# A change to a kernel

A Trainium2 kernel in Tile for eight cores. Each change is traced through the code before it is run; then its result is given, and at the end why.

## The inputs

From the reference program:

~~~python
kernel_name = 'mk_cond_seq_d1_seqx_r2_45b632'
~~~

The reference program's inputs, by name, type and shape, before any split over the cores:

~~~text
x: bfloat16 [2, 2048, 512]
cond_1024: bfloat16 [2, 512]
L0_cond_Wqkv: bfloat16 [512, 1536]
L0_cond_Wproj: bfloat16 [512, 512]
L0_cond_bproj: bfloat16 [512]
L0_cond_W1: bfloat16 [512, 2048]
L0_cond_b1: bfloat16 [2048]
L0_cond_W2: bfloat16 [2048, 512]
L0_cond_b2: bfloat16 [512]
L0_cond_g1: bfloat16 [512]
L0_cond_be1: bfloat16 [512]
L0_cond_g2: bfloat16 [512]
L0_cond_be2: bfloat16 [512]
L0_cond_Wada: bfloat16 [512, 3072]
L0_cond_bada: bfloat16 [3072]
~~~

## The kernel

This version passes the check below.

~~~python
from contextlib import ExitStack
import concourse.bass as bass
from concourse import mybir
from concourse.kernels.custom_comms.operand import DstId, remote_transfer
from concourse.libnrt import TRN2_NUM_CORES_PER_NODE, PhysicalAddress, get_dma_mask_from_physical, logical_to_physical_core_id
BF = mybir.dt.bfloat16
F32 = mybir.dt.float32
I32 = mybir.dt.int32
ALU = mybir.AluOpType
ACTF = mybir.ActivationFunctionType
ENG = mybir.EngineType
GROUPS = [list(range(8))]
D = 512
T = 2048
SCALE = 32.0 ** -0.5
NP = 6
ROW_SUM = (1e-26, 1e30)
def input_shard_spec():
    return {"x": (None, None, None)}
def gather_plan(node_parity):
    phys = [logical_to_physical_core_id(lg, node_parity, trn_type="TRN2") for lg in range(TRN2_NUM_CORES_PER_NODE)]
    plan = {}
    for lg, ph in enumerate(phys):
        root = phys[lg - lg % 8]
        plan[ph] = (lg % 8, root, get_dma_mask_from_physical(ph, root))
    arrivals = {}
    for rank, root, mask in plan.values():
        arrivals[root] = arrivals.get(root, 0) + bin(mask).count("1")
    return plan, arrivals
LAT = 0.2
class Model:
    def __init__(self, **start):
        self.t = start
        self.bank_free = [0.0, 0.0]
        self.bank_open = [False, False]
        self.tasks = []
    def op(self, eng, dur, ready=0.0):
        self.t[eng] = max(self.t[eng], ready) + dur
        return self.t[eng] + LAT
    def pe(self, n, cols, ready=0.0):
        return self.op("PE", n * (cols / 2073 + 0.016), ready)
    def bank(self, n=2):
        free = [f for f, o in zip(self.bank_free[:n], self.bank_open) if not o]
        return min(free) if free else None
    def take(self, n=2):
        i = min((f, -i, i) for i, (f, o) in enumerate(zip(self.bank_free[:n], self.bank_open)) if not o)[2]
        self.bank_open[i] = True
        return i
    def give(self, i, at):
        self.bank_open[i] = False
        self.bank_free[i] = at
    def add(self, rank, gen):
        task = [rank, gen, next(gen, None)]
        if task[2]:
            self.tasks.append(task)
            self.tasks.sort(key=lambda e: e[0])
    def advance(self, task):
        task[2] = next(task[1], None)
        if task[2] is None:
            self.tasks.remove(task)
    def has_work(self):
        for task in self.tasks:
            r = task[2][0]()
            if task[0] >= 10 and task[2][1] and r is not None and r <= self.t["PE"] + 0.5:
                return True
        return False
    def run(self, warm_up, hurry, until=lambda: False):
        while self.tasks and not until():
            now = self.t["PE"]
            pick, later, near = None, None, None
            limit = hurry()
            for task in self.tasks:
                ready, cost, eng = task[2]
                r = ready()
                if r is None:
                    continue
                if cost == 0:
                    if r <= now + 0.1 and (eng is None or self.t[eng] <= now + 0.3):
                        pick = task
                        break
                elif r <= now + 0.05:
                    if task[0] < 10 or limit is None or now + cost <= limit:
                        pick = task
                        break
                    near = near or task
                    continue
                if later is None or r < later[0]:
                    later = (r, task)
            if pick is None:
                if later is None and near is None:
                    raise RuntimeError("the schedule is stuck")
                if later is None:
                    pick = near
                else:
                    idle = min(later[0] - now - 0.1, 0.6)
                    if idle > 0.35:
                        warm_up(int(idle / 0.27))
                        self.t["PE"] = now + 0.27 * int(idle / 0.27)
                        continue
                    pick = later[1]
            self.advance(pick)
def kernel(tc, ins, outs):
    nc = tc.nc
    x, cond = ins["x"], ins["cond_1024"]
    Wqkv, Wproj, bproj = ins["L0_cond_Wqkv"], ins["L0_cond_Wproj"], ins["L0_cond_bproj"]
    W1, b1, W2, b2 = ins["L0_cond_W1"], ins["L0_cond_b1"], ins["L0_cond_W2"], ins["L0_cond_b2"]
    g1, be1, g2, be2 = ins["L0_cond_g1"], ins["L0_cond_be1"], ins["L0_cond_g2"], ins["L0_cond_be2"]
    Wada, bada = ins["L0_cond_Wada"], ins["L0_cond_bada"]
    out = outs[0]
    pid = nc.partition_id()
    bsel = nc.snap(nc.s_assert_within(pid >> 2, 0, 1))
    hg = nc.snap(nc.s_assert_within(pid & 3, 0, 3))
    with ExitStack() as es:
        cst = es.enter_context(tc.sbuf_pool(name="cst", bufs=1))
        wk = es.enter_context(tc.sbuf_pool(name="wk", bufs=2))
        ppool = es.enter_context(tc.sbuf_pool(name="pp", bufs=NP))
        ps_av = es.enter_context(tc.psum_pool(name="ps_av", bufs=1))
        ps_g = es.enter_context(tc.psum_pool(name="ps_g", bufs=1))
        M = Model(PE=22.5, ACT=22.0, DVE=23.5, POOL=23.5)
        n_g = [0]
        def g_tile(shape, dtype, name, i=None):
            if i is None:
                n_g[0] += 1
                i = n_g[0] % 2
            if i > 1:
                t = spare[i // 2 - 1][:, i % 2, :]
                return t if len(shape) == 2 else t.rearrange("p (a b) -> p a b", a=shape[1])
            return ps_g.tile(shape, dtype, name=name, tag=f"g{i}")
        spare = []
        rows = cst.tile([24, 128], BF, name="rows")
        r4 = lambda ap: ap.rearrange("(k c) -> k c", c=128)
        xb = cst.tile([128, 16, D], BF, name="xb")
        xv = x.rearrange("b (n p) f -> b p n f", p=128)[bass.ds(bsel, 1)].rearrange("b p n f -> (b p) n f")
        wada = cst.tile([128, 4, 1024], BF, name="wada", tag="early")
        wadb = cst.tile([128, 4, 2048], BF, name="wadb", tag="big")
        wadav = Wada.rearrange("(k p) n -> p k n", p=128)
        wq = cst.tile([128, 4, 3, 128], BF, name="wq")
        wqv = Wqkv.rearrange("(k p) (j h c) -> p k j h c", p=128, j=3, c=128)
        nc.sync.dma_start(out=xb[:, 0:4, :], in_=xv[:, 0:4, :])
        nc.sync.dma_start(out=wada[:, :, 0:512], in_=wadav[:, :, 0:512])
        nc.scalar.dma_start(out=rows[0:8, :], in_=cond.rearrange("b (k c) -> (b k) c", c=128))
        nc.scalar.dma_start(out=rows[8:16, :], in_=r4(bada[0:1024]))
        nc.scalar.dma_start(out=rows[16:20, :], in_=r4(g1))
        nc.scalar.dma_start(out=rows[20:24, :], in_=r4(be1))
        nc.scalar.preload_act_table_set("natural_log_exp_and_others")
        nc.sync.dma_start(out=wada[:, :, 512:1024], in_=wadav[:, :, 512:1024])
        for j in (1, 0, 2):
            nc.sync.dma_start(out=wq[:, :, j, :], in_=wqv[:, :, j, bass.ds(hg, 1), :].rearrange("p k h c -> p k (h c)"))
        nc.sync.dma_start(out=xb[:, 4:8, :], in_=xv[:, 4:8, :])
        for c in range(2, 4):
            nc.sync.dma_start(out=xb[:, 4 * c:4 * c + 4, :], in_=xv[:, 4 * c:4 * c + 4, :])
        nc.sync.dma_start(out=wadb[:], in_=wadav[:, :, 1024:3072])
        b1r = cst.tile([16, 128], BF, name="b1r")
        nc.sync.dma_start(out=b1r[:], in_=r4(b1))
        vecs = cst.tile([128, 8, D], BF, name="vecs")
        nc.sync.dma_start(out=vecs[:, 0:4, :], in_=bada[1024:3072].rearrange("(o n f) -> o n f", o=1, f=D).broadcast_to([128, 4, D]))
        for i, v in enumerate((bproj, b2, g2, be2)):
            nc.sync.dma_start(out=vecs[:, 4 + i, :], in_=v.rearrange("(o f) -> o f", o=1).broadcast_to([128, D]))
        xr = cst.tile([128, 4, D], BF, name="xr")
        for b in range(2):
            src = x[b].rearrange("(q s a) f -> s a q f", q=4, s=8)[bass.ds(pid, 1)].rearrange("s a q f -> (s a) q f")
            nc.sync.dma_start(out=xr[64 * b:64 * b + 64], in_=src)
        wp = cst.tile([128, 4, D], BF, name="wp")
        nc.sync.dma_start(out=wp[:], in_=Wproj.rearrange("(k p) n -> p k n", p=128))
        w1 = cst.tile([128, 4, 2048], BF, name="w1")
        w2 = cst.tile([128, 16, D], BF, name="w2")
        ident = cst.tile([128, 128], BF, name="ident")
        nc.gpsimd.memset(ident[:], 0.0)
        nc.gpsimd.affine_select(out=ident[:], in_=ident[:], pattern=[[-1, 128]], compare_op=ALU.not_equal, fill=1.0, base=0, channel_multiplier=1)
        cap = cst.tile([128, 4, 128], BF, name="cap")
        nc.gpsimd.memset(cap[:], 3e38)
        nc.gpsimd.affine_select(out=cap[:], in_=cap[:], pattern=[[0, 4], [1, 128]], compare_op=ALU.is_ge, fill=0.0, base=0, channel_multiplier=-1)
        vv = cst.tile([128, 16, 4, 33], BF, name="vv")
        nc.gpsimd.memset(vv[:, :, :, 32:33], 1.0)
        epsc = cst.tile([128, 1], F32, name="epsc")
        nc.vector.memset(epsc[:], 1e-5)
        ones = cst.tile([128, 1], BF, name="ones")
        nc.vector.memset(ones[:], 1.0)
        mhalf = cst.tile([128, 4], F32, name="mhalf")
        nc.gpsimd.memset(mhalf[:], -0.5)
        zero = cst.tile([128, 512], BF, name="zero")
        nc.vector.memset(zero[:], 0.0)
        es.enter_context(tc.manual_schedule(engines={ENG.PE, ENG.Activation, ENG.DVE, ENG.Pool, ENG.SP}))
        def warm_up(n):
            free = M.bank()
            if free is None:
                return
            i = M.take()
            M.give(i, free)
            warm = g_tile([128, 512], F32, "warm", i)
            for _ in range(n):
                nc.tensor.matmul(warm[:], lhsT=zero[:, 0:128], rhs=zero[:], start=True, stop=True)
        def ln_stats(src, st):
            for i, t in enumerate(src):
                nc.vector.bn_stats(st[0][:, i, :], t)
            for i, t in enumerate(src):
                nc.vector.bn_aggr(st[1][:, i, :], st[0][:, i, :])
        def ln_rstd(st, act=False):
            if act:
                nc.scalar.activation(st[2][:], st[1][:, :, 1], ACTF.Ln, bias=epsc[:])
                nc.scalar.activation(st[2][:], st[2][:], ACTF.Exp, scale=-0.5)
                return
            nc.gpsimd.tensor_scalar(st[2][:], st[1][:, :, 1], 1e-5, None, op0=ALU.add)
            nc.gpsimd.tensor_tensor(st[2][:], st[2][:], mhalf[:, 0:st[2].shape[1]], ALU.pow)
        def ln_shift(st):
            nc.vector.scalar_tensor_tensor(st[3][:], st[1][:, :, 0], -1.0, st[2][:], ALU.mult, ALU.mult)
        def ln_tiles(n):
            return [wk.tile([128, n, 6], F32, name=f"st{n}"), wk.tile([128, n, 2], F32, name=f"mv{n}"),
                    wk.tile([128, n], F32, name=f"rs{n}"), wk.tile([128, n], F32, name=f"nm{n}")]
        def normalise(c, st, tiles):
            for i in tiles:
                nc.vector.tensor_scalar(xb[:, 4 * c + i, :], xb[:, 4 * c + i, :], st[2][:, i:i + 1], st[3][:, i:i + 1], op0=ALU.mult, op1=ALU.add)
        def part(st, lo, hi):
            return [t[:, lo:hi] for t in st]
        qT = cst.tile([128, T], BF, name="qT")
        kT = cst.tile([128, T], BF, name="kT")
        warm_up(4)
        tp = g_tile([128, 24], BF, "tp")
        nc.tensor.transpose(tp[:], rows[:], ident[0:24, 0:24])
        warm_up(9)
        cols = cst.tile([128, 24], F32, name="cols")
        nc.vector.tensor_copy(cols[:], tp[:])
        sgm = cst.tile([128, 8], F32, name="sgm")
        nc.vector.tensor_scalar(sgm[:], cols[:, 0:8], -80.0, None, op0=ALU.max)
        nc.scalar.activation(sgm[:], sgm[:], ACTF.Exp, scale=-1.0)
        nc.vector.tensor_scalar(sgm[:], sgm[:], 1.0, None, op0=ALU.add)
        nc.vector.reciprocal(sgm[:], sgm[:])
        sil = cst.tile([128, 2, 4], BF, name="sil")
        nc.vector.tensor_tensor(sil[:].rearrange("p b k -> p (b k)"), cols[:, 0:8], sgm[:], ALU.mult)
        st0 = ln_tiles(4)
        for lo in (0, 2):
            ln_stats([xb[:, lo + i, :] for i in range(2)], part(st0, lo, lo + 2))
            ln_rstd(part(st0, lo, lo + 2), act=True)
        for lo in (0, 2):
            ln_shift(part(st0, lo, lo + 2))
            normalise(0, st0, (lo,))
            i = lo + 1
            nc.scalar.activation(xb[:, i, :], xb[:, i, :], ACTF.Identity, scale=st0[2][:, i:i + 1], bias=st0[3][:, i:i + 1])
        mps = g_tile([128, 8, 2], F32, "mps")
        for ct in range(8):
            for k in range(4):
                nc.tensor.matmul(mps[:, ct, :], lhsT=wada[:, k, 128 * ct:128 * ct + 128], rhs=sil[:, :, k], start=(k == 0), stop=(k == 3))
        moda = cst.tile([128, 8], F32, name="moda")
        nc.vector.tensor_tensor(moda[:], mps[:, :, bass.ds(bsel, 1)].rearrange("p c o -> p (c o)"), cols[:, 8:16], ALU.add)
        G1 = cst.tile([128, 4], F32, name="G1")
        S1 = cst.tile([128, 4], F32, name="S1")
        nc.vector.scalar_tensor_tensor(G1[:], moda[:, 4:8], 1.0, cols[:, 16:20], ALU.add, ALU.mult)
        nc.vector.scalar_tensor_tensor(S1[:], moda[:, 4:8], 1.0, cols[:, 20:24], ALU.add, ALU.mult)
        nc.vector.tensor_tensor(S1[:], S1[:], moda[:, 0:4], ALU.add)
        xmT0 = wk.tile([128, 4, 512], BF, name="xmT")
        def modulate(c, dst, ct, t_ps):
            if c < 2 and ct % 2:
                nc.scalar.activation(dst, t_ps, ACTF.Identity, scale=G1[:, ct:ct + 1], bias=S1[:, ct:ct + 1])
            else:
                nc.vector.tensor_scalar(dst, t_ps, G1[:, ct:ct + 1], S1[:, ct:ct + 1], op0=ALU.mult, op1=ALU.add)
        with tc.psum_pool(name="ps_t", bufs=1) as ps_t:
            t4 = [ps_t.tile([128, 512], BF, name=f"t4{ct}") for ct in range(4)]
            for i in range(4):
                for ct in range(4):
                    nc.tensor.transpose(t4[ct][:, 128 * i:128 * i + 128], xb[:, i, 128 * ct:128 * ct + 128], ident[:])
            for ct in range(4):
                modulate(0, xmT0[:, ct, :], ct, t4[ct][:])
        ps_s = es.enter_context(tc.psum_pool(name="ps_s", bufs=1))
        pk = g_tile([128, 512], F32, "pk")
        pq = g_tile([128, 512], F32, "pq")
        for k in range(4):
            nc.tensor.matmul(pk[:], lhsT=wq[:, k, 1, :], rhs=xmT0[:, k, :], start=(k == 0), stop=(k == 3))
            nc.tensor.matmul(pq[:], lhsT=wq[:, k, 0, :], rhs=xmT0[:, k, :], start=(k == 0), stop=(k == 3))
        st1 = ln_tiles(4)
        ln_stats([xb[:, 4 + i, :] for i in range(2)], part(st1, 0, 2))
        nc.scalar.activation(kT[:, 0:512], pk[:], ACTF.Copy)
        nc.vector.tensor_copy(qT[:, 0:512], pq[:])
        ln_rstd(part(st1, 0, 2), act=True)
        ln_stats([xb[:, 6 + i, :] for i in range(2)], part(st1, 2, 4))
        ln_shift(part(st1, 0, 2))
        normalise(1, st1, (0, 1))
        at = {}
        def when(*keys):
            def ready():
                return max((at[k] for k in keys), default=0.0) if all(k in at for k in keys) else None
            return ready
        def with_bank(*keys):
            def ready():
                r, f = when(*keys)(), M.bank()
                return None if r is None or f is None else max(r, f)
            return ready
        def any_bank(*keys):
            def ready():
                r, f = when(*keys)(), M.bank(6)
                return None if r is None or f is None else max(r, f)
            return ready
        def now():
            return 0.0
        at["loaded"] = 0.0
        def v_proj(c, xmT):
            yield with_bank(("xm", c)), 0.26, None
            g = M.take()
            p = g_tile([128, 4, 128], F32, "v_ps", g)
            for i in range(4):
                if i:
                    yield now, 0.26, None
                for k in range(4):
                    nc.tensor.matmul(p[:, i, :], lhsT=xmT[:, k, 128 * i:128 * i + 128], rhs=wq[:, k, 2, :], start=(k == 0), stop=(k == 3))
                e = M.pe(4, 128)
            nc.vector.tensor_copy(vv[:, 4 * c:4 * c + 4, :, 0:32], p[:].rearrange("p t (h d) -> p t h d", h=4))
            at["v", c] = M.op("DVE", 0.6, e)
            M.give(g, at["v", c])
        def prep(c, arrival):
            at["x", c] = arrival
            st = ln_tiles(4)
            for lo in (0, 2):
                for i in (lo, lo + 1):
                    yield when(("x", c), ("n", 1) if c == 2 else ("q", 2)), 0, "DVE"
                    nc.vector.bn_stats(st[0][:, i, :], xb[:, 4 * c + i, :])
                    M.op("DVE", 0.6)
                for i in (lo, lo + 1):
                    nc.vector.bn_aggr(st[1][:, i, :], st[0][:, i, :])
                e = M.op("DVE", 0.2)
            ln_rstd(st)
            at["rstd", c] = M.op("POOL", 1.1, e)
            yield when(("rstd", c)), 0, "DVE"
            ln_shift(st)
            e = M.op("DVE", 0.2)
            for i in range(4):
                eng, name, dur = (nc.vector, "DVE", 0.33)
                eng.tensor_scalar(xb[:, 4 * c + i, :], xb[:, 4 * c + i, :], st[2][:, i:i + 1], st[3][:, i:i + 1], op0=ALU.mult, op1=ALU.add)
                e = M.op(name, dur, e)
            at["n", c] = e
        silr = cst.tile([128, 4, 2, 64], BF, name="silr")
        def prep1():
            yield now, 0, None
            ln_rstd(part(st1, 2, 4), act=True)
            e = M.op("ACT", 0.5)
            at["rstd", 1] = e
            yield when(("rstd", 1)), 0, None
            ln_shift(part(st1, 2, 4))
            normalise(1, st1, (2, 3))
            at["n", 1] = M.op("DVE", 0.8, e)
            nc.vector.tensor_copy(silr[:], sil[:].rearrange("p b (k o) -> p k b o", o=1).to_broadcast([128, 4, 2, 64]))
            M.op("DVE", 0.35)
        def evacuate(dst, src, e):
            if M.t["ACT"] < M.t["DVE"]:
                nc.scalar.activation(dst, src, ACTF.Copy)
                return M.op("ACT", 0.5, e)
            nc.vector.tensor_copy(dst, src)
            return M.op("DVE", 0.6, e)
        def qkv(c):
            xmT = None
            for cc in (0, 2):
                yield with_bank(("n", c)), 0.26, None
                if xmT is None:
                    xmT = wk.tile([128, 4, 512], BF, name="xmT")
                g = M.take()
                t_ps = g_tile([128, 2, 512], BF, "t_ps2", g)
                for ct in (cc, cc + 1):
                    if ct > cc:
                        yield now, 0.26, None
                    for i in range(4):
                        nc.tensor.transpose(t_ps[:, ct - cc, 128 * i:128 * i + 128], xb[:, 4 * c + i, 128 * ct:128 * ct + 128], ident[:])
                    e = M.pe(4, 128)
                for ct in (cc, cc + 1):
                    modulate(c, xmT[:, ct, :], ct, t_ps[:, ct - cc, :])
                    e = M.op("ACT" if c < 2 and ct % 2 else "DVE", 0.66 if c < 2 and ct % 2 else 0.46, e)
                M.give(g, e)
            at["xm", c] = e
            for j, dst in ((1, kT), (0, qT)):
                yield with_bank(("xm", c)), 0.26, None
                g = M.take()
                p = g_tile([128, 512], F32, "qk_ps", g)
                for k in range(4):
                    if k:
                        yield now, 0.26, None
                    nc.tensor.matmul(p[:], lhsT=wq[:, k, j, :], rhs=xmT[:, k, :], start=(k == 0), stop=(k == 3))
                    e = M.pe(1, 512)
                e = evacuate(dst[:, 512 * c:512 * c + 512], p[:], e)
                M.give(g, e)
            at["q", c] = e
            yield from v_proj(c, xmT)
        plans = [gather_plan(0), gather_plan(1)]
        n_arms = TRN2_NUM_CORES_PER_NODE if plans[0] == plans[1] else 4 * TRN2_NUM_CORES_PER_NODE
        mod = {}
        def token_mods():
            at["wadb"] = 33.0
            m = []
            for i in range(4):
                yield with_bank("wadb", ("q", 2)), 0.26, None
                g = M.take()
                p = g_tile([128, 512], F32, "m_ps", g)
                for k in range(4):
                    if k:
                        yield now, 0.26, None
                    nc.tensor.matmul(p[:], lhsT=silr[:, k].rearrange("p b o -> p (b o)"), rhs=wadb[:, k, 512 * i:512 * i + 512], start=(k == 0), stop=(k == 3))
                    e = M.pe(1, 512)
                t = cst.tile([128, 512], F32 if i != 1 else BF, name=f"mt{i}")
                nc.vector.tensor_tensor(t[:], p[:], vecs[:, i, :], ALU.add)
                e = M.op("DVE", 0.6, e)
                M.give(g, e)
                m.append(t)
            yield with_bank(), 0.1, None
            g = M.take()
            tb = g_tile([128, 16], BF, "tb", g)
            nc.tensor.transpose(tb[:], b1r[:], ident[0:16, 0:16])
            nc.vector.tensor_copy(b1c[:], tb[:])
            M.give(g, M.op("DVE", 0.1, M.pe(1, 16)))
            gta, shm, scm, gtm = m
            G2 = cst.tile([128, 512], BF, name="G2")
            S2 = cst.tile([128, 512], BF, name="S2")
            gb = cst.tile([128, 512], F32, name="gb")
            gb2 = cst.tile([128, 512], F32, name="gb2")
            xg = cst.tile([128, 4, 512], F32, name="xg", tag="early")
            nc.gpsimd.tensor_tensor(gb[:], gta[:], vecs[:, 4, :], ALU.mult)
            nc.gpsimd.tensor_tensor(xg[:, 0, :], xr[:, 0, :], gb[:], ALU.add)
            at["xg"] = M.op("POOL", 2.3, e)
            yield now, 0, "DVE"
            nc.vector.scalar_tensor_tensor(G2[:], scm[:], 1.0, vecs[:, 6, :], ALU.add, ALU.mult)
            M.op("DVE", 0.6)
            yield now, 0, "DVE"
            nc.vector.scalar_tensor_tensor(S2[:], scm[:], 1.0, vecs[:, 7, :], ALU.add, ALU.mult)
            M.op("DVE", 0.6)
            yield now, 0, "DVE"
            nc.vector.tensor_tensor(S2[:], S2[:], shm[:], ALU.add)
            at["mods"] = max(M.op("DVE", 0.35), at["xg"])
            nc.gpsimd.tensor_tensor(gb2[:], gtm[:], vecs[:, 5, :], ALU.mult)
            for q in range(1, 4):
                nc.gpsimd.tensor_tensor(xg[:, q, :], xr[:, q, :], gb[:], ALU.add)
            M.op("POOL", 4.4)
            mod.update(gta=gta, gtm=gtm, G2=G2, S2=S2, xg=xg, gb2=gb2)
        b1c = cst.tile([128, 16], F32, name="b1c")
        oins, ch = {}, {}
        def proj(qb):
            yield with_bank("mods", ("o", qb), ("xn", qb - 1)), 0.5, None
            oin = oins[qb]
            g = M.take()
            t_ps = g_tile([128, 8, 64], BF, "t_ps", g)
            for r in range(8):
                nc.tensor.transpose(t_ps[:, r, :], oin[:, r, :], ident[0:64, 0:64])
            e = M.pe(8, 128)
            oT = wk.tile([128, 4, 2, 64], BF, name="oT", bufs=3)
            nc.vector.tensor_copy(oT[:], t_ps[:].rearrange("p (b h) a -> p h b a", b=2))
            e = M.op("DVE", 0.4, e)
            M.give(g, e)
            at["oT", qb] = e
            yield any_bank(("oT", qb)), 0.26, None
            g = M.take(6)
            p = g_tile([128, 512], F32, "pr_ps", g)
            for h in range(4):
                if h:
                    yield now, 0.26, None
                nc.tensor.matmul(p[:], lhsT=oT[:, h].rearrange("p b a -> p (b a)"), rhs=wp[:, h, :], start=(h == 0), stop=(h == 3))
                e = M.pe(1, 512)
            x2 = wk.tile([128, 512], F32, name="x2")
            nc.vector.tensor_tensor(x2[:], p[:], mod["gta"][:], ALU.mult)
            e = M.op("DVE", 0.6, e)
            M.give(g, e)
            nc.vector.tensor_tensor(x2[:], x2[:], mod["xg"][:, qb, :], ALU.add)
            st = ln_tiles(1)
            ln_stats([x2[:]], st)
            e = M.op("DVE", 1.5)
            ln_rstd(st)
            x2b = wk.tile([128, 512], F32, name="x2b", bufs=4)
            nc.gpsimd.tensor_tensor(x2b[:], x2[:], mod["gb2"][:], ALU.add)
            at["rs2", qb] = M.op("POOL", 1.0, e)
            M.op("POOL", 1.1)
            yield when(("rs2", qb)), 0, None
            ln_shift(st)
            xn = wk.tile([128, 512], BF, name="xn2", bufs=3)
            nc.vector.tensor_scalar(xn[:], x2[:], st[2][:], st[3][:], op0=ALU.mult, op1=ALU.add)
            nc.vector.tensor_tensor(xn[:], xn[:], mod["G2"][:], ALU.mult)
            nc.vector.tensor_tensor(xn[:], xn[:], mod["S2"][:], ALU.add)
            at["xn", qb] = M.op("DVE", 1.4, at["rs2", qb])
            ch[qb] = dict(xn=xn, x2b=x2b)
            yield with_bank(("xn", qb)), 0.3, None
            g = M.take()
            t_ps = g_tile([128, 4, 128], BF, "t_ps", g)
            for ct in range(4):
                nc.tensor.transpose(t_ps[:, ct, :], xn[:, 128 * ct:128 * ct + 128], ident[:])
            e = M.pe(4, 128)
            xT = wk.tile([128, 4, 128], BF, name="xT", bufs=4)
            nc.vector.tensor_copy(xT[:], t_ps[:])
            at["xT", qb] = M.op("DVE", 0.35, e)
            M.give(g, at["xT", qb])
            ch[qb]["xT"] = xT
        hs = []
        def w1_part(qb, half, g4):
            xT = ch[qb]["xT"]
            g = M.take(6)
            hp = g_tile([128, 4, 128], F32, "h_ps", g)
            for i in range(4):
                if i:
                    yield now, 0.26, None
                ht = 4 * g4 + i
                for k in range(4):
                    nc.tensor.matmul(hp[:, i, :], lhsT=w1[:, k, 128 * ht:128 * ht + 128], rhs=xT[:, k, :], start=(k == 0), stop=(k == 3))
                e = M.pe(4, 128)
            if half is None:
                for i in range(4):
                    ht = 4 * g4 + i
                    nc.scalar.activation(hT[:, 3, ht, :], hp[:, i, :], ACTF.Gelu, bias=b1c[:, ht:ht + 1])
                e = M.op("ACT", 1.0, e)
                at["h", qb, g4] = e
            else:
                bias = b1c[:, 4 * g4:4 * g4 + 4].rearrange("p (g o) -> p g o", o=1).to_broadcast([128, 4, 128])
                nc.vector.tensor_tensor(hs[0][:, half, 4 * g4:4 * g4 + 4, :], hp[:], bias, ALU.add)
                e = M.op("DVE", 0.6, e)
            M.give(g, e)
            return e
        def ffn1(qb, half):
            for g4 in range(4):
                yield any_bank(("xT", qb), "w1"), 0.26, None
                if not hs:
                    hs.append(cst.tile([128, 3, 16, 128], F32, name="hs", tag="big"))
                e = yield from w1_part(qb, half, g4)
            at["hs", qb] = e
        def send(qb, ps):
            n = len(ps)
            w = D // n
            Y = (xb[:, 0:8, :], xb[:, 8:16, :], vecs[:], xb[:, 0:8, :])[qb]
            ov = [out[b].rearrange("(q s a) f -> q a s f", q=4, s=8)[qb] for b in range(2)]
            with tc.collective(replica_groups=GROUPS, shared_outs=[Y], sems=1 + n) as cc:
                entered = cc.remote_sem_update_broadcast(cc.sems[n]).ins
                for i, p in enumerate(ps):
                    c = slice(w * i, w * i + w)
                    y1 = wk.tile([128, 512], F32, name="y1")
                    nc.vector.tensor_tensor(y1[:, c], p[:, 0:w], mod["gtm"][:, c], ALU.mult)
                    y = wk.tile([128, w], BF, name=f"yo{n}", bufs=2 * n)
                    nc.vector.tensor_tensor(y[:], y1[:, c], ch[qb]["x2b"][:, c], ALU.add)
                    for arm in tc.SwitchCoreId([ENG.Pool], n=n_arms):
                        plan, arrivals = plans[arm.node_id_4 & 1]
                        rank, root, mask = plan[arm.pa.phys]
                        to = PhysicalAddress.from_phys(root)
                        cc.remote_dma_fused([remote_transfer(dst_ids=[DstId(rid=to.rid, pnc=to.pnc)], dma_engine_mask=mask,
                                                             remote_sem=cc.sems[i].sem, src=y[:], dst=Y[:, rank, c])])
                        if rank == 0:
                            cc.wait_inc(cc.sems[i], arrivals[root], acquire=[Y[:, :, c]])
                    if i == 0:
                        cc.wait_inc(cc.sems[n], entered.remote_sem_inc(), acquire=[Y])
                    for b in range(2):
                        nc.sync.dma_start(out=ov[b][:, :, c], in_=Y[64 * b:64 * b + 64, :, c])
        hT = cst.tile([128, 4, 16, 128], BF, name="hT")
        def w2_part(p, half, ks, c=slice(0, D)):
            for k in ks:
                nc.tensor.matmul(p, lhsT=hT[:, half, k, :], rhs=w2[:, k, c], start=(k == 0), stop=(k == 15))
                e = M.pe(1, c.stop - c.start)
            return e
        def ffn2(qb, half):
            yield any_bank(("hT", qb), "w2"), 0.26, None
            g = M.take(6)
            p = g_tile([128, 512], F32, "y_ps", g)
            for k in range(16):
                if k:
                    yield now, 0.26, None
                e = w2_part(p[:], half, range(k, k + 1))
            at["y", qb] = e
            send(qb, [p])
            M.give(g, M.op("DVE", 1.2, e))
        halves = [(qb, j, a) for qb in range(4) for j in range(4 * qb + 4) for a in range(2)]
        s_half = [ps_s.tile([128, 2, 512], F32, name=f"s{a}", tag=f"s{a}") for a in range(2)]
        Ps, avs = {}, {}
        def first(n):
            qb, j, a = halves[n]
            return max(0, 128 * (j - 4 * qb))
        def qk_ready(n):
            qb, j, a = halves[n]
            if ("q", qb) not in at or (n >= NP and ("pv", n - NP) not in at):
                return None
            return max(at["q", qb], at["exp", n - 2] if n > 1 else 0.0)
        next_qk = [0]
        def paired(qb, j):
            if (qb, j) not in modes:
                modes[qb, j] = M.has_work() and (qb < 3 or j < 5)
            return modes[qb, j]
        modes = {}
        def qk_gen():
            for n, (qb, j, a) in enumerate(halves):
                q0 = first(n)
                w = 512 - q0
                if n == 14:
                    nc.scalar.dma_start(out=w1[:], in_=W1.rearrange("(k p) n -> p k n", p=128))
                    at["w1"] = M.t["ACT"] + 9.0
                if n == 32:
                    nc.scalar.dma_start(out=w2[:], in_=W2.rearrange("(k p) n -> p k n", p=128))
                    at["w2"] = M.t["ACT"] + 9.0
                both = paired(qb, j)
                if a and both:
                    continue
                last = n + 1 if both else n
                next_qk[0] = last
                yield (lambda: qk_ready(last)), w / 2073 + 0.11, None
                for m in range(n, last + 1):
                    for h in (2 * (m % 2), 2 * (m % 2) + 1):
                        nc.tensor.matmul(s_half[m % 2][:, h % 2, q0:512], lhsT=kT[32 * h:32 * h + 32, 128 * j:128 * j + 128],
                                         rhs=qT[32 * h:32 * h + 32, 512 * qb + q0:512 * qb + 512], start=True, stop=True,
                                         tile_position=(32 * h, 0))
                e = M.op("PE", w / 2073 + 0.11)
                for m in range(n, last + 1):
                    P = ppool.tile([128, 2, 512], BF, name="P")
                    Ps[m] = P
                    nc.scalar.activation(P[:, :, q0:512], s_half[m % 2][:, :, q0:512], ACTF.Exp, scale=SCALE)
                    at["exp", m] = M.op("ACT", 0.06 + w / 600, e)
            next_qk[0] = None
            spare.extend(ps_s.tile([128, 2, 512], F32, name=f"x{a}", tag=f"s{a}") for a in range(2))
            M.bank_free += [at["exp", n - 1]] * 2 + [at["exp", n]] * 2
            M.bank_open += [False] * 4
        def hurry():
            n = next_qk[0]
            r = None if n is None else qk_ready(n)
            return None if r is None else max(r, M.t["ACT"] - 0.6) + 0.15
        def mask_gen():
            for n, (qb, j, a) in enumerate(halves):
                if j < 4 * qb:
                    continue
                yield when(("exp", n)), 0, None
                P, q0 = Ps[n], first(n)
                nc.vector.tensor_tensor(P[:, :, q0:q0 + 128], P[:, :, q0:q0 + 128], cap[:, 0:2], ALU.min)
                at["mask", n] = M.op("DVE", 0.2, at["exp", n])
        def pv_gen():
            at["av", -1] = 0.0
            for n, (qb, j, a) in enumerate(halves):
                d = j - 4 * qb
                m = (4 - max(d, 0)) * 2
                yield when(("mask" if d >= 0 else "exp", n), ("v", j // 4), ("av", qb - 1)), 0.025 * m + 0.1, None
                if j == 0 and a == 0:
                    avs[qb] = [ps_av.tile([128, 2, 4, 33], F32, name=f"av{i}", tag=f"av{i}") for i in range(2)]
                P = Ps.pop(n)
                for i in range(max(d, 0), 4):
                    for h in (2 * a, 2 * a + 1):
                        nc.tensor.matmul(avs[qb][i // 2][:, i % 2, h, :], lhsT=P[:, h - 2 * a, 128 * i:128 * i + 128], rhs=vv[:, j, h, :],
                                         start=(j == 0 and i % 2 == 0 and h == 0), stop=(d == i), skip_group_check=True)
                e = M.op("PE", 0.025 * m + 0.1)
                at["pv", n] = e
                if d == 3 and a == 1:
                    finish_block(qb)
                    at["av", qb] = M.op("DVE", 2.2, e)
                    at["o", qb] = at["av", qb] + 3.0
        inv = cst.tile([128, 4, 4, 4, 1], F32, name="inv")
        def share_guard():
            flat = inv[:].rearrange("p b t h o -> p (b t h o)")
            ok = cst.tile([128, 64], F32, name="ok")
            nc.vector.tensor_scalar(ok[:], flat, 1.0 / ROW_SUM[0], None, op0=ALU.is_le)
            nc.vector.scalar_tensor_tensor(ok[:], flat, 1.0 / ROW_SUM[1], ok[:], ALU.is_ge, ALU.mult)
            cnt = cst.tile([128, 16], BF, name="cnt")
            nc.vector.memset(cnt[:], 0.0)
            with nc.allow_low_precision("counts up to 64"):
                nc.vector.reduce_sum(cnt[:, 0:1], ok[:], axis=mybir.AxisListType.X)
            every = cst.tile([128, 8, 16], BF, name="every")
            with tc.collective(replica_groups=GROUPS, shared_outs=[every[:]], sems=1) as cc:
                inc = cc.remote_dma_broadcast_einops(every[:], cnt[:], remote_sem=cc.sems[0], repeat="R p f -> S p R f")
                cc.wait_inc(cc.sems[0], inc, acquire=[every[:]])
            return every
        def guard_count(every):
            p = g_tile([1, 128], F32, "cnt_ps")
            nc.tensor.matmul(p[:], lhsT=ones[:], rhs=every[:].rearrange("p r f -> p (r f)"), start=True, stop=True)
            tot = cst.tile([1, 1], I32, name="tot")
            with nc.allow_low_precision("a whole number below 2^24"):
                nc.vector.reduce_sum(tot[:], p[:], axis=mybir.AxisListType.X)
            return tot
        def finish_block(qb):
            av = avs.pop(qb)
            o = wk.tile([64, 4, 2, 4, 32], BF, name="o")
            for i in range(2):
                rc = inv[:, qb, 2 * i:2 * i + 2]
                nc.vector.reciprocal(rc, av[i][:, :, :, 32:33])
                for g in range(2):
                    r = slice(64 * g, 64 * g + 64)
                    nc.vector.tensor_tensor(o[:, 2 * i:2 * i + 2, g], av[i][r, :, :, 0:32], rc[r].to_broadcast([64, 2, 4, 32]), ALU.mult)
            exchange(qb, o)
        def exchange(qb, o):
            oin = wk.tile([64, 8, 128], BF, name="oin")
            with tc.collective(replica_groups=GROUPS, shared_outs=[oin[:]], sems=1) as cc:
                inc = cc.remote_dma_broadcast_einops(oin[:], o[:].rearrange("p t i h d -> p (t i) (h d)"), remote_sem=cc.sems[0],
                                                     rearrange="R p S c -> S p R c")
                cc.wait_inc(cc.sems[0], inc, acquire=[oin[:]])
            oins[qb] = oin
        def gelu(half):
            nc.scalar.activation(hT[:, half].rearrange("p b c -> p (b c)"), hs[0][:, half].rearrange("p b c -> p (b c)"), ACTF.Gelu)
            return M.op("ACT", 1.76)
        def gelus():
            yield when(("hs", 0), ("hs", 1), ("xT", 2)), 0, None
            M.op("ACT", 1.3, max(at["hs", 0], at["hs", 1]))
            for i in range(2):
                at["hT", i] = gelu(i)
            if next_qk[0] is not None:
                nc.scalar.preload_act_table_set("natural_log_exp_and_others")
                M.op("ACT", 1.3)
                yield when(("hs", 2), ("exp", len(halves) - 1)), 0, None
                M.op("ACT", 1.3)
            yield when(("hs", 2)), 0, None
            at["hT", 2] = gelu(2)
        def tail():
            for g4 in range(4):
                yield any_bank(("xT", 3), "w1"), 0.26, None
                yield from w1_part(3, None, g4)
            p3 = [ps_av.tile([128, 256], F32, name=f"y3{i}", tag=f"av{i}") for i in range(2)]
            lo, hi = slice(0, 256), slice(256, 512)
            for i, (c, g4) in enumerate(((lo, 0), (hi, 0), (lo, 1), (hi, 1), (lo, 2), (hi, 2), (lo, 3), (hi, 3))):
                yield when(("h", 3, g4)), 0.53, None
                w2_part(p3[i % 2][:], 3, range(4 * g4, 4 * g4 + 4), c)
            send(3, p3)
            total.append(guard_count(every[0]))
        total, every = [], []
        def guard():
            yield now, 0, None
            every.append(share_guard())
            M.op("DVE", 0.6)
        def after(*keys):
            yield when(*keys), 0, None
        def chain(*gens):
            for g in gens:
                yield from g
        at["xm", 0] = at["q", 0] = at["xn", -1] = 0.0
        M.add(0, mask_gen())
        M.add(1, qk_gen())
        M.add(2, pv_gen())
        M.add(3, gelus())
        M.add(5, chain(proj(3), guard()))
        M.add(45, chain(after(("xT", 3)), tail()))
        M.add(10, chain(v_proj(0, xmT0), qkv(1), qkv(2), qkv(3)))
        M.add(4, prep1())
        M.add(11, chain(prep(2, 23.5), prep(3, 25.0)))
        M.add(12, token_mods())
        for qb in range(3):
            M.add(21 + qb, proj(qb))
            M.add(31 + qb, ffn1(qb, qb))
        for qb in range(3):
            M.add(41 + qb, ffn2(qb, qb))
        M.run(warm_up, hurry)
        def attention_with_max(qb):
            o = wk.tile([64, 4, 2, 4, 32], BF, name="o")
            for i in range(4):
                qt = 4 * qb + i
                n = 128 * (qt + 1)
                for h in range(4):
                    hp = slice(32 * h, 32 * h + 32)
                    s = hs[0][:, 1].rearrange("p b c -> p (b c)")
                    for c in range(0, n, 512):
                        w = min(n - c, 512)
                        p = spare[c // 512 % 2]
                        nc.tensor.matmul(p[:, 0, 0:w], lhsT=qT[hp, n - 128:n], rhs=kT[hp, c:c + w],
                                         start=True, stop=True, tile_position=(32 * h, 0))
                        nc.vector.tensor_copy(s[:, c:c + w], p[:, 0, 0:w])
                    nc.vector.tensor_tensor(s[:, n - 128:n], s[:, n - 128:n], bound[:], ALU.min)
                    m = wk.tile([128, 1], F32, name="row_max")
                    nc.vector.reduce_max(m[:], s[:, 0:n], axis=mybir.AxisListType.X)
                    nc.vector.tensor_scalar(m[:], m[:], -SCALE, None, op0=ALU.mult)
                    Pf = hT[:, 1].rearrange("p b c -> p (b c)")
                    nc.scalar.activation(Pf[:, 0:n], s[:, 0:n], ACTF.Exp, scale=SCALE, bias=m[:])
                    av = ps_av.tile([128, 33], F32, name="av_max", tag=f"av{h % 2}")
                    for c in range(0, qt + 1, 4):
                        ts = range(c, min(c + 4, qt + 1))
                        t_ps = g_tile([128, 4, 128], BF, "t_ps")
                        for t in ts:
                            nc.tensor.transpose(t_ps[:, t - c, :], Pf[:, 128 * t:128 * t + 128], ident[:])
                        PT = wk.tile([128, 4, 128], BF, name="PT")
                        nc.vector.tensor_copy(PT[:, 0:len(ts)], t_ps[:, 0:len(ts)])
                        for t in ts:
                            nc.tensor.matmul(av[:], lhsT=PT[:, t - c, :], rhs=vv[:, t, h, :], start=(t == 0), stop=(t == qt))
                    rc = wk.tile([128, 1], F32, name="rc_max")
                    nc.vector.reciprocal(rc[:], av[:, 32:33])
                    for g in range(2):
                        r = slice(64 * g, 64 * g + 64)
                        nc.vector.tensor_scalar(o[:, i, g, h, :], av[r, 0:32], rc[r], None, op0=ALU.mult)
            exchange(qb, o)
        in_range = nc.values_load(total[0][0:1, 0:1], min_val=0, max_val=8 * 128 * 64)
        with tc.If(in_range < 8 * 128 * 64):
            bound = cst.tile([128, 128], F32, name="bound")
            nc.gpsimd.memset(bound[:], 3e38)
            nc.gpsimd.affine_select(out=bound[:], in_=bound[:], pattern=[[-1, 128]], compare_op=ALU.is_ge, fill=-3e38, base=0, channel_multiplier=1)
            for qb in range(4):
                nc.scalar.preload_act_table_set("natural_log_exp_and_others")
                attention_with_max(qb)
                M.bank_open = [False] * 6
                at.update({("o", qb): 0.0, ("hT", 0): 0.0})
                for _ in chain(proj(qb), ffn1(qb, 0)):
                    pass
                gelu(0)
                for _ in ffn2(qb, 0):
                    pass
~~~

## The check

Each version is built for the chip and then run in the instruction-level simulator with its race detector on. The run must end, and the outputs must be finite and agree with the reference within bounds. A version can fail by a data race, a semaphore race, a deadlock, NaN or inf, wrong values, a read of memory that it has not written, or a refusal by the build. The simulator fills memory that was never written with NaN and refuses most reads of bytes that still belong to an earlier tile. Tile gives a tile its slot at its first write; tiles of one tag take their slots in the order in which the code first writes them, while other ready work may be reordered; a deadlock over slots is found when the kernel is built. The race detector takes semaphore waits and drains, with what follows from them, as order. Queue order serves between TensorE's matmuls and transposes, except in the row-tile case below; on another engine it does not order a compute instruction's write after an earlier compute instruction's read, whatever the distance. It also counts as data races, when nothing orders them, two engines on one PSUM bank and 32-partition quadrant, reads included; two matmuls from different row tiles of one tiling mode into one bank and quadrant; and two Pool instructions in which different Q7 cores both read or both write the same 16 partitions, the cores being counted from each operand's start partition. A wait on an engine's compute instruction covers its earlier compute instructions. Most reads of SBUF or PSUM bytes last written under another tensor's name are refused, padding included.

## Change 1, to the kernel above

~~~diff
--- before.py
+++ after.py
@@ -511,31 +511,44 @@
                     hs.append(cst.tile([128, 3, 16, 128], F32, name="hs", tag="big"))
                 e = yield from w1_part(qb, half, g4)
             at["hs", qb] = e
-        def send(qb, ps):
-            n = len(ps)
-            w = D // n
-            Y = (xb[:, 0:8, :], xb[:, 8:16, :], vecs[:], xb[:, 0:8, :])[qb]
-            ov = [out[b].rearrange("(q s a) f -> q a s f", q=4, s=8)[qb] for b in range(2)]
-            with tc.collective(replica_groups=GROUPS, shared_outs=[Y], sems=1 + n) as cc:
-                entered = cc.remote_sem_update_broadcast(cc.sems[n]).ins
-                for i, p in enumerate(ps):
-                    c = slice(w * i, w * i + w)
-                    y1 = wk.tile([128, 512], F32, name="y1")
-                    nc.vector.tensor_tensor(y1[:, c], p[:, 0:w], mod["gtm"][:, c], ALU.mult)
-                    y = wk.tile([128, w], BF, name=f"yo{n}", bufs=2 * n)
-                    nc.vector.tensor_tensor(y[:], y1[:, c], ch[qb]["x2b"][:, c], ALU.add)
-                    for arm in tc.SwitchCoreId([ENG.Pool], n=n_arms):
-                        plan, arrivals = plans[arm.node_id_4 & 1]
-                        rank, root, mask = plan[arm.pa.phys]
-                        to = PhysicalAddress.from_phys(root)
-                        cc.remote_dma_fused([remote_transfer(dst_ids=[DstId(rid=to.rid, pnc=to.pnc)], dma_engine_mask=mask,
-                                                             remote_sem=cc.sems[i].sem, src=y[:], dst=Y[:, rank, c])])
-                        if rank == 0:
-                            cc.wait_inc(cc.sems[i], arrivals[root], acquire=[Y[:, :, c]])
-                    if i == 0:
-                        cc.wait_inc(cc.sems[n], entered.remote_sem_inc(), acquire=[Y])
-                    for b in range(2):
-                        nc.sync.dma_start(out=ov[b][:, :, c], in_=Y[64 * b:64 * b + 64, :, c])
+        class Gather:
+            def __init__(self, ys):
+                self.stack = ExitStack()
+                self.ys = ys
+                self.cc = self.stack.enter_context(tc.collective(replica_groups=GROUPS, shared_outs=ys, sems=1 + len(ys)))
+                self.entered = self.cc.remote_sem_update_broadcast(self.cc.sems[len(ys)]).ins
+                self.sent = 0
+            def send(self, qb, p, c):
+                cc, i, Y = self.cc, self.sent, self.ys[self.sent]
+                self.sent += 1
+                w = c.stop - c.start
+                y1 = wk.tile([128, 512], F32, name="y1")
+                nc.vector.tensor_tensor(y1[:, c], p, mod["gtm"][:, c], ALU.mult)
+                y = wk.tile([128, w], BF, name=f"yo{w}", bufs=3)
+                nc.vector.tensor_tensor(y[:], y1[:, c], ch[qb]["x2b"][:, c], ALU.add)
+                for arm in tc.SwitchCoreId([ENG.Pool], n=n_arms):
+                    plan, arrivals = plans[arm.node_id_4 & 1]
+                    rank, root, mask = plan[arm.pa.phys]
+                    to = PhysicalAddress.from_phys(root)
+                    cc.remote_dma_fused([remote_transfer(dst_ids=[DstId(rid=to.rid, pnc=to.pnc)], dma_engine_mask=mask,
+                                                         remote_sem=cc.sems[i].sem, src=y[:], dst=Y[:, rank, :])])
+                    if rank == 0:
+                        cc.wait_inc(cc.sems[i], arrivals[root], acquire=[Y])
+                if i == 0:
+                    cc.wait_inc(cc.sems[len(self.ys)], self.entered.remote_sem_inc(), acquire=self.ys)
+                for b in range(2):
+                    ov = out[b].rearrange("(q s a) f -> q a s f", q=4, s=8)[qb][:, :, c]
+                    nc.sync.dma_start(out=ov, in_=Y[64 * b:64 * b + 64])
+                if self.sent == len(self.ys):
+                    self.stack.close()
+        gathers = []
+        def open_gather():
+            yield when("guard"), 0, None
+            last = [wk.tile([128, 8, 256], BF, name="ylast", tag="xmT") for _ in range(2)]
+            for y in last:
+                nc.gpsimd.memset(y[:], 0.0)
+            gathers.append(Gather([xb[:, 0:8, :], xb[:, 8:16, :], vecs[:], last[0][:], last[1][:]]))
+            at["gather"] = 0.0
         hT = cst.tile([128, 4, 16, 128], BF, name="hT")
         def w2_part(p, half, ks, c=slice(0, D)):
             for k in ks:
@@ -550,8 +563,9 @@
                 if k:
                     yield now, 0.26, None
                 e = w2_part(p[:], half, range(k, k + 1))
+            yield when("gather"), 0, None
             at["y", qb] = e
-            send(qb, [p])
+            gathers[-1].send(qb, p[:], slice(0, D))
             M.give(g, M.op("DVE", 1.2, e))
         halves = [(qb, j, a) for qb in range(4) for j in range(4 * qb + 4) for a in range(2)]
         s_half = [ps_s.tile([128, 2, 512], F32, name=f"s{a}", tag=f"s{a}") for a in range(2)]
@@ -692,16 +706,19 @@
                 yield from w1_part(3, None, g4)
             p3 = [ps_av.tile([128, 256], F32, name=f"y3{i}", tag=f"av{i}") for i in range(2)]
             lo, hi = slice(0, 256), slice(256, 512)
+            yield when(("y", 0), ("y", 1), ("y", 2)), 0, None
             for i, (c, g4) in enumerate(((lo, 0), (hi, 0), (lo, 1), (hi, 1), (lo, 2), (hi, 2), (lo, 3), (hi, 3))):
                 yield when(("h", 3, g4)), 0.53, None
                 w2_part(p3[i % 2][:], 3, range(4 * g4, 4 * g4 + 4), c)
-            send(3, p3)
+            gathers[-1].send(3, p3[0][:], lo)
+            gathers[-1].send(3, p3[1][:], hi)
             total.append(guard_count(every[0]))
         total, every = [], []
         def guard():
             yield now, 0, None
             every.append(share_guard())
             M.op("DVE", 0.6)
+            at["guard"] = 0.0
         def after(*keys):
             yield when(*keys), 0, None
         def chain(*gens):
@@ -712,7 +729,7 @@
         M.add(1, qk_gen())
         M.add(2, pv_gen())
         M.add(3, gelus())
-        M.add(5, chain(proj(3), guard()))
+        M.add(5, chain(proj(3), guard(), open_gather()))
         M.add(45, chain(after(("xT", 3)), tail()))
         M.add(10, chain(v_proj(0, xmT0), qkv(1), qkv(2), qkv(3)))
         M.add(4, prep1())
@@ -773,5 +790,6 @@
                 for _ in chain(proj(qb), ffn1(qb, 0)):
                     pass
                 gelu(0)
+                gathers.append(Gather([xb[:, 8 * (qb % 2):8 * (qb % 2) + 8, :]]))
                 for _ in ffn2(qb, 0):
                     pass
~~~

### Trace

1. The diff by hunk.
 - `send` becomes class `Gather`. It is one collective over a list `ys`, with `1 + len(ys)` semaphores, kept open by an ExitStack until the last region is sent. Tags `yo1` and `yo2` become `yo512` and `yo256`, three buffers each.
 - `open_gather` adds two `ylast` tiles [128, 8, 256] BF under tag `xmT`, two Pool memsets, and a `Gather` over five regions.
 - `ffn2` yields on "gather" after its 16 matmuls, with its PSUM bank still taken.
 - `tail` waits for `("y", 0..2)` and sends two column halves of 256.
 - `guard` sets `at["guard"]`, and the rank 5 chain gains `open_gather()`.
 - The fallback opens a one-region `Gather` per `qb`.

2. Shapes. For sends 0 to 2, `c = slice(0, 512)`, p is [128, 512], and `Y[:, rank, :]` is [128, 512] in `xb[:, 0:8]`, `xb[:, 8:16]` and `vecs`. For the tail, p3[0] is [128, 256], `y1[:, lo]` and `y1[:, hi]` match it, and `ylast` gives [128, 256] per rank. The output view `[:, :, c]` per batch takes `Y[64*b:64*b+64]`, 64 by 8 by w. All agree.

3. Send order. `self.sent` indexes the region by call order. All three `ffn2` generators may wait on "gather", and they are picked in rank order 41, 42, 43. If hT 2 is late, `ffn2(2)` is still third, because `tail` yields on `("y", 2)`. The sequence 0, 1, 2, 3lo, 3hi is built once for all cores, so the semaphore indices agree. `stack.close()` runs at sent == 5.

4. Semaphores. Region i has its own `cc.sems[i]`, incremented only by that region's transfers, and the root waits for `arrivals[root]`. The entry semaphore is `cc.sems[5]`, waited on once at i == 0. No semaphore carries two regions. The entry wait formerly made at each send is gone for regions 1 to 4, but each region is written once per collective. The old reuse of `xb[:, 0:8]` for qb 3 is gone as well, and the one entry names all five regions.

5. Is any region still needed when the gather opens? `xb` is last read by the transposes of `qkv(3)`. `vecs` is last read by `token_mods` (`gb2`, G2, S2), in program order before `proj(3)`, which waits on "mods". `open_gather` follows `proj(3)` and `guard`. Entry is thus traced after those reads, with the regions named in `shared_outs`. The internal order inside the collective is not printed.

6. New tiles. `xmT` has two slots of 4*512*2 = 4096 bytes, and `ylast` is 8*256*2 = 4096. The writers in order are xmT0, c = 1, 2, 3, then `ylast` twice. The last reader, `v_proj(3)`, finished before pv of block 3 ended, so both slots can be released. Non-root cores also run `nc.sync.dma_start(out=ov, in_=Y[...])`. For the halves they read the memset's zeros under the tile's own name, and `xb` and `vecs` hold older data of their own. No read of unwritten bytes arises.

7. Space is close, so in bytes per partition. Large constants: xb 16384, early 8192, big 24576, wq 3072, vecs 8192, xr and wp 8192, w1 and w2 32768, hT 16384, qT and kT 8192, ident, cap, vv and zero 6528, silr 1024, mt 7168, G2 and S2 2048, gb and gb2 4096. That is 146816. Small constants come to about 2272. Pool wk: xmT 8192, oT 3072, x2 4096, x2b 8192, xn2 3072, xT 4096, y1 4096, yo 3072 + 1536, o 4096, oin 4096, PT 2048, statistics 768, which is 50432. P takes 12288. The sum is 211808 against about 212,800, and the change adds 512. It fits if the usable figure is about 208 KiB.

8. Other collectives. `exchange(3)` and `share_guard` each close before `open_gather` runs, so none is opened inside the long one. In the fallback, `exchange` closes before `Gather([...])`, and its single region closes it inside `ffn2`. `proj` there does not read `xb`, and `yo512` rotates over completed sends.

9. Can bank bookkeeping stick? "gather" needs `proj(3)` to finish, and `proj(3)` asks twice for `with_bank`, which sees only g0 and g1. Each `ffn2` does `g = M.take(6)` and holds the bank until "gather". Should two of them hold g0 and g1, `proj(3)` is never ready and `run` raises "the schedule is stuck".

10. How likely is that? Six banks exist after `spare.extend`, and `take(6)` picks the oldest free one. The backlog is about 40 us of PE work (qkv 15, mods 4.2, three proj 6, three ffn1 15). Slack beside the exponentials is about 28 us or less, so `ffn1(1)` and `ffn1(2)` (ranks 32, 33) probably run to the end of attention, ahead of rank 41. `ffn2(0)` would then start around the 5 us bubble before `o 3`, or after it, with six banks rotating. Three held banks need not contain both g banks, but they can. If `ffn1(2)` ended early, both would be taken. The printed durations leave this open without running the model.

11. `tail` afterwards needs `any_bank`. Three held banks leave three, and `y` releases them once "gather" is set. `p3` uses the av banks after block 3. This closes.

12. Cross-core blocking. The root's Pool waits at each region for transfers that every core issues unconditionally in the same order. Each core's Pool reaches its send i without needing the root to have passed any of these waits, so no cycle appears.

13. Weighing. Data order, shapes, semaphores and space hold. The riskiest new access is the peers' write into `ylast`; it is closed by the `Gather` call that lists both tiles in `shared_outs`. The open danger is step 9, a build-time stall over g0 and g1, possible but not shown. The forecast is a narrow pass, with deadlock as the main alternative.

Verdict before the run: it passes the check (chance of passing: 57 in 100).

### Result

The version passed the check.

## Why change 1 passed

A near version read memory that it had not written, or went out of bounds:

~~~text
concourse.bass_interp.WorkerFailure: Worker process crashed during simulation: 2 (exit code 1), 3 (exit code 1), 4 (exit code 1), 5 (exit code 1), 6 (exit code 1), 7 (exit code 1), 8 (exit code 1)
Worker 2 raised RuntimeError: Attempt to read data for sbuf tensor ylast_2056 (id: 193) accessed memory that's potentially conflicting with
- xmT_654 (line 352, id: 71)
E
~~~

From that version to this one:

~~~diff
--- before.py
+++ after.py
@@ -546,4 +546,6 @@
             yield when("guard"), 0, None
             last = [wk.tile([128, 8, 256], BF, name="ylast", tag="xmT") for _ in range(2)]
+            for y in last:
+                nc.gpsimd.memset(y[:], 0.0)
             gathers.append(Gather([xb[:, 0:8, :], xb[:, 8:16, :], vecs[:], last[0][:], last[1][:]]))
             at["gather"] = 0.0
~~~

Of the five regions of the long gather, only the two `ylast` tiles are new, and they take slots of tag `xmT`. `nc.sync.dma_start(out=ov, in_=Y[64 * b:64 * b + 64])` stands outside the `SwitchCoreId` arms, so every core reads its own Y. Peers push only into the root's Y (`root = phys[lg - lg % 8]`), and only the rank 0 arm announces arrivals. On the other seven cores nothing fills `last[0]` or `last[1]` except `nc.gpsimd.memset(y[:], 0.0)`.

The near version lacks that memset. Workers 2 to 8 crashed and worker 1 is not listed; that worker 1 is the root is likely. The message says a read of `ylast_2056` met bytes of `xmT_654`: the two tiles share tag `xmT`, and both take 4096 bytes per partition. The message does not print the reading instruction, but the output DMA is the only read of `ylast` in the printed code. The deciding rule, from the stated check and the message, is that most reads of bytes last written under another tensor's name are refused, this output DMA's among them.

The memset writes all 8 x 256 columns on 128 partitions under the new name, before `Gather` lists the tiles. The earlier regions, `xb` and `vecs`, needed none: their own loads fill them on every core. The fallback's regions are slices of `xb`. The bank held across `yield when("gather")` did not stick, since this build finished.

On a chip. No chip run of this version is shown, and a pass in the simulator leaves that open.

The trace in hindsight. The forecast was right. Step 6 decided it: it named the non-root output DMA and the zeros under the tile's own name.

Step 12 is false: "The root's Pool waits at each region". By default `cc.wait_inc` executes nothing and holds no engine; later accesses to the buffers in `acquire=`, here the output DMAs, wait. Step 13's "riskiest new access is the peers' write into `ylast`" is false too: the near run failed on a local read, on cores that receive nothing.

Step 7's sum recounts to 211808, leaving about 1,000 below about 212,800. The pass settles that the space fits and that step 9's stall did not arise on this schedule; another schedule was not run. Step 10's slack was an estimate. Step 5 rested on the collective's unprinted internal order.

To carry over. When a gather's destination moves from long-lived tensors to a fresh pool tile, list the cores that receive nothing but still run the common read-out, and find the write under the new name that fills the tile there.
